# A change to a kernel

A Trainium2 kernel in raw Bass. Each change is traced through the code before it is run; then its result is given, and at the end why.

## The inputs

From the reference program:

~~~python
kernel_name = 'mk_prb_d1_jaxref_r8_2dfa84'
_drawn_inputs = setup_inputs
def setup_inputs(seed: int=0):
    np.random.seed(seed)
    _w = jnp.asarray
    def _L0_attn_setup():
        import jax, jax.numpy as jnp
        import numpy as np
        D_INNER, DT_RANK, D_STATE = (256, 64, 16)
        B_SZ, L = (2, 128)
        key = jax.random.key(seed)
        ks = jax.random.split(key, 4)
        x = jax.random.normal(ks[0], (B_SZ, L, D_INNER), dtype=jnp.float32)
        W_xproj = jax.random.normal(ks[1], (DT_RANK + 2 * D_STATE, D_INNER), dtype=jnp.float32) * (1.0 / np.sqrt(D_INNER))
        W_dt = jax.random.normal(ks[2], (D_INNER, DT_RANK), dtype=jnp.float32) * (1.0 / np.sqrt(DT_RANK))
        b_dt = jax.random.normal(ks[3], (D_INNER,), dtype=jnp.float32) * 0.01
        A_log = jnp.log(jnp.broadcast_to(jnp.arange(1, D_STATE + 1, dtype=jnp.float32), (D_INNER, D_STATE)))
        D = jnp.ones((D_INNER,), dtype=jnp.float32)
        return {'x': x, 'W_xproj': W_xproj, 'W_dt': W_dt, 'b_dt': b_dt, 'A_log': A_log, 'D': D}
    _L0_attn_in = _L0_attn_setup()
    def _L0_ffn_setup():
        import jax, jax.numpy as jnp
        import numpy as np
        B, S, H = (2, 128, 256)
        E, K = (8, 2)
        F = 176
        FS = 704
        NORM_TOPK = False
        def _swiglu(x, wg, wu, wd):
            return jax.nn.silu(x @ wg) * (x @ wu) @ wd
        key = jax.random.key(seed)
        ks = jax.random.split(key, 9)
        s = 0.02
        return {'hidden_states': jax.random.normal(ks[0], (B, S, H), dtype=jnp.float32), 'Wr': jax.random.normal(ks[1], (H, E), dtype=jnp.float32) * s, 'Wg': jax.random.normal(ks[2], (E, H, F), dtype=jnp.float32) * s, 'Wu': jax.random.normal(ks[3], (E, H, F), dtype=jnp.float32) * s, 'Wd': jax.random.normal(ks[4], (E, F, H), dtype=jnp.float32) * s, 'Sg': jax.random.normal(ks[5], (H, FS), dtype=jnp.float32) * s, 'Su': jax.random.normal(ks[6], (H, FS), dtype=jnp.float32) * s, 'Sd': jax.random.normal(ks[7], (FS, H), dtype=jnp.float32) * s, 'Wsg': jax.random.normal(ks[8], (H, 1), dtype=jnp.float32) * s}
    _L0_ffn_in = _L0_ffn_setup()
    _d = {'L0_attn_x': _L0_attn_in['x'], 'L0_attn_W_xproj': _L0_attn_in['W_xproj'], 'L0_attn_W_dt': _L0_attn_in['W_dt'], 'L0_attn_b_dt': _L0_attn_in['b_dt'], 'L0_attn_A_log': _L0_attn_in['A_log'], 'L0_attn_D': _L0_attn_in['D'], 'L0_ffn_Wr': _L0_ffn_in['Wr'], 'L0_ffn_Wg': _L0_ffn_in['Wg'], 'L0_ffn_Wu': _L0_ffn_in['Wu'], 'L0_ffn_Wd': _L0_ffn_in['Wd'], 'L0_ffn_Sg': _L0_ffn_in['Sg'], 'L0_ffn_Su': _L0_ffn_in['Su'], 'L0_ffn_Sd': _L0_ffn_in['Sd'], 'L0_ffn_Wsg': _L0_ffn_in['Wsg']}
    _x0 = _d['L0_attn_x']
    _d['L0_attn_x'] = jax.random.normal(jax.random.fold_in(jax.random.key(seed), 1), (2, 512, 256), dtype=_x0.dtype)
    del _x0
    return _d
def setup_inputs(seed=0):
    import zlib
    import numpy as np
    out = dict(_drawn_inputs(seed))
    spreads = {'L0_attn_D': (1.0, 0.6)}
    factors = {'L0_attn_b_dt': 36.513,
     'L0_ffn_Wr': 8.0,
     'L0_ffn_Wg': 8.0,
     'L0_ffn_Wu': 8.0,
     'L0_ffn_Wd': 8.0,
     'L0_ffn_Sg': 8.0,
     'L0_ffn_Su': 8.0,
     'L0_ffn_Sd': 8.0,
     'L0_ffn_Wsg': 8.0}
    for name, (base, spread) in spreads.items():
        noise = np.random.default_rng([zlib.crc32(name.encode()), seed]).standard_normal(out[name].shape)
        drawn = base * np.exp(spread * noise) if base else spread * noise
        out[name] = jnp.asarray(drawn.astype(out[name].dtype))
    for name, factor in factors.items():
        out[name] = (out[name] * factor).astype(out[name].dtype)
    return out
~~~

## The kernel

This version passes the check below. Parts that the changes do not touch are left out, as marked.

~~~python
from contextlib import ExitStack
import concourse.bass as bass
from concourse import mybir
ALU = mybir.AluOpType
ACT = mybir.ActivationFunctionType
AX = mybir.AxisListType
F32 = mybir.dt.float32
F32R = mybir.dt.float32r
BF16 = mybir.dt.bfloat16
P = 128
NB = 2
L = 512
H = 256
KC = H // P
TB = L // P
NT = NB * TB
R = 64
N = 16
# ... lines 19 to 21 left out
F = FS + E * FE
TAIL = F - N * P
TOPK = 2
EPS = 1e-5
# ... lines 26 to 31 stand in the diff
    with ctx:
        def sb(name, shape, dt=F32):
            return ctx.enter_context(nc.sbuf_tensor(name, shape, dt))
        def sem(name):
            return ctx.enter_context(nc.semaphore(name))
        def sems(name, n):
            return [sem(f"{name}{k}") for k in range(n)]
        ps = ctx.enter_context(nc.psum_tensor("ps", [P, 8, 512], F32))
        xt = sb("xt", [P, NT, H])
        xn = sb("xn", [P, NT, H])
        yacc = sb("yacc", [P, NT, H])
        xnT = sb("xnT", [P, KC, NB * L])
        xh = sb("xh", [P, KC, NB * L], F32R)
        xl = sb("xl", [P, KC, NB * L], F32R)
        delta = sb("delta", [P, KC, NB * L])
        u = sb("u", [P, KC, NB * L])
        soft = sb("soft", [P, KC, NB * L])
        dtr = sb("dtr", [R, NB, L])
        wsm_s = sb("wsm_s", [P, KC, SM])
        wdel_s = sb("wdel_s", [P, KC, R])
# ... lines 52 to 59 stand in the diff
        sel = sb("sel", [SK, N * P + F], BF16)
# ... lines 61 to 67 stand in the diff
        sm = sb("sm", [P, NT, SM])
        rmx = sb("rmx", [P, NT])
        lg = sb("lg", [P, NT, E + 1])
# ... lines 71 to 76 left out
        zt = sb("zt", [P, NT, PARTS, STP])
        raw = sb("raw", [SK, NB, 2, L])
        stack = sb("stack", [SK, NB, 2, L], BF16)
        mid = sb("mid", [SK, L], BF16)
        rest = sb("rest", [SK, L])
        bb = sb("bb", [P, 2, L])
        bx = sb("bx", [P, 2, KC, L])
        h = sb("h", [P, 2, KC, L])
        th = sb("th", [P, 2, L])
        us = sb("us", [P, 2, L])
        cb = sb("cb", [P, 2, L])
        ag = sb("ag", [P, 2, L])
        hid = sb("hid", [P, 2, L])
        wg_r = sb("wg_r", [P, 2, 2, KC, P])
        wg_h = sb("wg_h", [P, 2, 2, KC, P], F32R)
        wg_l = sb("wg_l", [P, 2, 2, KC, P], F32R)
        wd_r = sb("wd_r", [P, 2, H])
        x_in = sems("x_in", NB)
        con_in, wsm_in, wdel_in, wb_in, wdt_in = map(sem, ("con_in", "wsm_in", "wdel_in", "wb_in", "wdt_in"))
        bdt_in, alog_in, dsk_in, sel_in = map(sem, ("bdt_in", "alog_in", "dsk_in", "sel_in"))
        wg_in = sems("wg_in", 2)
        wd_in = sems("wd_in", 2)
        stored = sem("stored")
        dve_chain = sem("dve_chain")
# ... lines 101 to 109 stand in the diff
        xl_ready = sem("xl_ready")
        sm_ps = sem("sm_ps")
        dtr_ps = sem("dtr_ps")
        dtr_ready = sem("dtr_ready")
        rb_ps = sem("rb_ps")
        rb_ready = sem("rb_ready")
        z_ps = sem("z_ps")
        z_abs = sem("z_abs")
        z_pos = sem("z_pos")
# ... lines 119 to 125 stand in the diff
        eg_ready = sem("eg_ready")
        zt_ready = sem("zt_ready")
        zt_ps = sem("zt_ps")
        rc_ready = sem("rc_ready")
        sm_copied = sem("sm_copied")
        stack_b = sem("stack_b")
        stack_c = sem("stack_c")
        b_ps = sem("b_ps")
        b_copied = sem("b_copied")
        bx_ready = sem("bx_ready")
        c_ps = sem("c_ps")
        c_copied = sem("c_copied")
        dA_ready = sem("dA_ready")
        scanned = sem("scanned")
# ... lines 140 to 145 stand in the diff
        tanh_ready = sem("tanh_ready")
        us_ready = sem("us_ready")
        ag_ready = sem("ag_ready")
        q_ready = sem("q_ready")
# ... lines 150 to 156 stand in the diff
            return slice(TB * b, TB * b + TB)
        def tokens(b):
            return slice(L * b, L * b + L)
        def state(b, n0, i):
            return N * b + n0 + 2 * i
        def chunk(b, n0, i):
            return (N + 1) * b + n0 + 2 * i
        def chunk_slot(b, n0):
            return ((N + 1) * b + n0) % 2
        def chunk_use(b, n0, i):
            return ((N + 1) * b + n0) // 2 + i + 1
        def after(b, n0):
# ... lines 169 to 175 stand in the diff
            with eng.Fori(0, N // 2 - 2) as i:
                step(b, 2, i)
                step(b, 3, i)
            for n0 in range(N - 2, N + 1):
                step(b, n0, 0)
                between(b, n0)
        block = ctx.enter_context(nc.Block())
        @block.sync
        def _(sp):
            xv = x.rearrange("(t p) d -> p t d", p=P)
            ov = out.rearrange("(t p) d -> p t d", p=P)
# ... lines 187 to 202 stand in the diff
                    src = wgu[bass.ds(n, 1)].rearrange("a p g k f -> (a p) g k f")
                    sp.dma_start(wg_r[:, slot, :, :, :], src).then_inc(wg_in[slot], 16)
                if not first:
                    sp.wait_ge(down_done, m - 1)
                if n0 == N:
                    sp.dma_start(wd_r[0:TAIL, slot, :], wd[N * P:F, :]).then_inc(wd_in[slot], 16)
                else:
                    sp.dma_start(wd_r[:, slot, :], wd[bass.ds(n * P, P), :]).then_inc(wd_in[slot], 16)
            def store(b):
                for k in range(2):
                    t = slice(TB * b + 2 * k, TB * b + 2 * k + 2)
# ... lines 214 to 325 stand in the diff
                act.wait_ge(z_abs, KC * (b + 1))
                act.activation(c, c, ACT.Exp, scale=-1.0).then_inc(act_chain, 1)
            def soft_log(b):
                c = soft[:, :, tokens(b)]
                act.wait_ge(act_chain, b + 1)
                act.activation(c, c, ACT.Ln, bias=1.0).then_inc(soft_ready, 1)
# ... lines 332 to 366 stand in the diff
                    act.wait_ge(delta_ready, b + 1)
                if b == 0 and n0 == 0:
                    act.wait_ge(A_ready, 1)
                else:
                    act.wait_ge(scanned, KC * (s - 1) + kc + 1)
                n = n0 + 2 * i
                act.activation(ps[:, DA + kc, :], delta[:, kc, tokens(b)], ACT.Exp,
                               scale=A[:, bass.ds(kc * N + n, 1)]).then_inc(dA_ready, 1)
# ... lines 375 to 412 stand in the diff
        def _(dve):
            chain = [0]
            def link(ins):
                chain[0] += 1
# ... lines 417 to 422 stand in the diff
                link(last)
# ... lines 424 to 441 stand in the diff
                link(dve.tensor_tensor(rest[:, :], r, s, ALU.subtract))
                link(dve.tensor_copy(mid[:, :], rest[:, :]))
                dve.tensor_copy(s[STP:2 * STP, :], mid[STP:2 * STP, :])
                dve.tensor_tensor(s[2 * STP:SK, :], rest[2 * STP:SK, :], mid[2 * STP:SK, :], ALU.subtract)\
                   .then_inc(done, 1)
                dve.wait_ge(done, b + 1)
# ... lines 448 to 454 stand in the diff
                dve.wait_ge(soft_ready, b + 1)
                dve.wait_ge(z_pos, KC * (b + 1))
                dve.tensor_tensor(delta[:, :, c], delta[:, :, c], soft[:, :, c], ALU.add).then_inc(delta_ready, 1)
            def logits(b):
                t = tiles(b)
                dve.wait_ge(sm_ps, TB * (b + 1))
                dve.tensor_copy(sm[:, t, :], ps[:, SMALL[b], 0:TB * SMP]
                                .rearrange("p (t c) -> p t c", c=SMP)[:, :, 0:SM]).then_inc(sm_copied, 1)
                dve.wait_ge(sm_copied, b + 1)
# ... lines 464 to 466 left out
                dve.tensor_scalar(lg[:, t, E], sm[:, t, SM_G], -1.0, 80.0, ALU.mult, ALU.min).then_inc(lg_ready, 1)
# ... lines 468 to 488 left out
            def low_w(b, n0, i):
                m, slot = chunk(b, n0, i), chunk_slot(b, n0)
                w = slice(0, rows_of(n0))
# ... lines 492 to 556 stand in the diff
                for k in range(2):
                    t = slice(TB * b + 2 * k, TB * b + 2 * k + 2)
                    dve.tensor_tensor(yacc[:, t, :], yacc[:, t, :], acc[:, 2 * k:2 * k + 2, :], ALU.add)\
                       .then_inc(y_final, 1)
            def step(b, n0, i):
# ... lines 562 to 584 stand in the diff
        @block.tensor
# ... lines 586 to 611 stand in the diff
                    t = TB * b + j
                    for kc in range(KC):
                        last = pe.matmul(ps[:, SMALL[b], SMP * j:SMP * j + SM], xnT[:, kc, t * P:(t + 1) * P],
                                         wsm_s[:, kc, :], start=kc == 0, stop=kc == KC - 1)
                    last.then_inc(sm_ps, 1)
            def turn_weights(b, bank):
                pe.wait_ge(zt_ready, b + 1)
                for j in range(TB):
                    last = pe.transpose(ps[0:SK, bank, j * P:(j + 1) * P],
# ... lines 621 to 643 stand in the diff
                s, slot = state(b, n0, i), n0 % 2
# ... lines 645 to 647 left out
                else:
                    pe.wait_ge(y_added, s)
# ... lines 650 to 652 left out
                last.then_inc(hT_ready, 1)
            def project(b, n0, which):
                slot = chunk_slot(b, n0)
                bank, done = ((GB, g_ready), (UB, u_ready))[which]
                c = tokens(b)
                for kc in range(KC):
                    for k, (w, xs) in enumerate(((wg_h, xh), (wg_h, xl), (wg_l, xh))):
# ... lines 660 to 727 stand in the diff
def kernel(L0_attn_x, L0_attn_W_xproj, L0_attn_W_dt, L0_attn_b_dt, L0_attn_A_log, L0_attn_D, L0_ffn_Wr,
# ... lines 729 to 733 left out
    def f(a):
        return np.asarray(a)
# ... lines 736 to 744 left out
    selectors = (np.arange(SK)[:, None] % STP == picked[None, :]).astype(ml_dtypes.bfloat16)
    arrays = {
# ... lines 747 to 751 left out
        "wdel": wx[:R].T.reshape(KC, P, R).transpose(1, 0, 2),
        "wb": np.tile(wx[R:], (PARTS, 1)).T.reshape(KC, P, SK).transpose(1, 0, 2),
# ... lines 754 to 760 stand in the diff
    arrays = {k: np.ascontiguousarray(v) for k, v in arrays.items()}
# ... lines 762 to 768 left out
~~~

## The check

Each version is built for the chip and then run in the instruction-level simulator with its race detector on. The run must end, and the outputs must be finite and agree with the reference within bounds. A version can fail by a data race, a semaphore race, a deadlock, NaN or inf, wrong values, a read of memory that it has not written, or a refusal by the build. The simulator fills memory that was never written with NaN and refuses most reads of bytes that still belong to an earlier tile. The race detector takes semaphore waits and drains, with what follows from them, as order. Queue order serves between TensorE's matmuls and transposes, except in the row-tile case below; on another engine it does not order a compute instruction's write after an earlier compute instruction's read, whatever the distance. It also counts as data races, when nothing orders them, two engines on one PSUM bank and 32-partition quadrant, reads included; two matmuls from different row tiles of one tiling mode into one bank and quadrant; and two Pool instructions in which different Q7 cores both read or both write the same 16 partitions, the cores being counted from each operand's start partition. A wait on an engine's compute instruction covers its earlier compute instructions. Most reads of SBUF or PSUM bytes last written under another tensor's name are refused, padding included.

## Change 1, to the kernel above

~~~diff
--- before.py
+++ after.py
@@ -26,6 +26,7 @@
 SM_R, SM_G, SM_C, SM, SMP = 0, E, E + 1, E + 1 + N, 32
 PARTS, STP = 3, 32
 SK = PARTS * STP
+WARM = 16
 DA, HT, GB, UB, ACC = 0, 2, 4, 5, 6
 def build(nc, x, wgu, wgu_tail, wd, wsm, wdel, wb, wdt, bdt, alog, dskip, consts, selectors, out):
     ctx = ExitStack()
@@ -52,8 +53,10 @@
         wb_s = sb("wb_s", [P, KC, SK])
         wdt_s = sb("wdt_s", [R, KC, P])
         bdt_s = sb("bdt_s", [P, KC])
+        dsk_s = sb("dsk_s", [P, KC])
         A = sb("A", [P, KC * N])
-        dsk = sb("dsk", [P, H])
+        dd = sb("dd", [P, KC, P])
+        warm = sb("warm", [P, L], BF16)
         con = sb("con", [P, P + E * E])
         ident = con[:, 0:P]
         lower = con[:, P:P + E * E].rearrange("p (a b) -> p a b", a=E)
@@ -61,7 +64,7 @@
         stats = sb("stats", [P, NT, 6])
         mv = sb("mv", [P, NT, 2])
         ve = sb("ve", [P, NT])
-        sd = sb("sd", [P, NT])
+        ln_v = sb("ln_v", [P, TB])
         rs = sb("rs", [P, NT])
         rt = sb("rt", [P, NT])
         nm = sb("nm", [P, NT])
@@ -101,9 +104,11 @@
         act_chain = sem("act_chain")
         pool_chain = sem("pool_chain")
         ve_ready = sem("ve_ready")
-        sd_ready = sem("sd_ready")
+        root_ready = sem("root_ready")
+        lnv_ready = sem("lnv_ready")
         nm_ready = sem("nm_ready")
-        xn_ready = sems("xn_ready", NB)
+        xn_dve = sem("xn_dve")
+        xn_act = sem("xn_act")
         xnT_ps = sem("xnT_ps")
         xnT_ready = sems("xnT_ready", KC)
         xh_ready = sem("xh_ready")
@@ -119,7 +124,9 @@
         soft_ready = sem("soft_ready")
         delta_ready = sem("delta_ready")
         u_written = sems("u_written", NB)
-        yinit_ready = sem("yinit_ready")
+        dd_ready = sem("dd_ready")
+        warm_ready = sem("warm_ready")
+        zt_zero = sem("zt_zero")
         A_exp = sem("A_exp")
         A_ready = sem("A_ready")
         lg_ready = sem("lg_ready")
@@ -140,6 +147,7 @@
         hT_ready = sem("hT_ready")
         y_added = sem("y_added")
         wh_ready = sem("wh_ready")
+        wl_first = sems("wl_first", 2)
         wl_ready = sem("wl_ready")
         g_ready = sem("g_ready")
         u_ready = sem("u_ready")
@@ -150,7 +158,8 @@
         hid_ready = sem("hid_ready")
         down_done = sem("down_done")
         y_final = sem("y_final")
-        SMALL = (UB, ACC + 1)
+        TURNED, FULL = (0, HT), (0, HT)
+        LOW, SMALL, RAWB = (GB, HT), (UB, ACC + 1), (ACC, ACC)
         hT = ps[:, HT:HT + 2, :].rearrange("p a (j d) -> p (a j) d", d=H)
         acc = ps[:, ACC:ACC + 2, :].rearrange("p a (j d) -> p (a j) d", d=H)
         def tiles(b):
@@ -169,7 +178,7 @@
             return (b, n0 + 1) if n0 < N else (b + 1, 0)
         def rows_of(n0):
             return P if n0 < N else TAIL
-        def steps(eng, b, step, between):
+        def steps(eng, b, step, between=lambda b, n0: None):
             for n0 in range(2):
                 step(b, n0, 0)
                 between(b, n0)
@@ -187,16 +196,17 @@
             sp.dma_start(xt[:, tiles(0), :], xv[:, tiles(0), :]).then_inc(x_in[0], 16)
             sp.dma_start(con[:, :], consts).then_inc(con_in, 16)
             sp.dma_start(wdel_s[:, :, :], wdel).then_inc(wdel_in, 16)
-            sp.dma_start(xt[:, tiles(1), :], xv[:, tiles(1), :]).then_inc(x_in[1], 16)
+            sp.dma_start(wsm_s[:, :, :], wsm).then_inc(wsm_in, 16)
             sp.dma_start(wb_s[:, :, :], wb).then_inc(wb_in, 16)
             sp.dma_start(wdt_s[:, :, :], wdt).then_inc(wdt_in, 16)
-            sp.dma_start(wsm_s[:, :, :], wsm).then_inc(wsm_in, 16)
             def load(b, n0, i):
                 m, slot = chunk(b, n0, i), chunk_slot(b, n0)
                 n = n0 + 2 * i
                 first = b == 0 and n0 < 2
-                if not first:
-                    sp.wait_ge(wl_ready, m - 1)
+                if b == 0 and n0 in (2, 3):
+                    sp.wait_ge(wl_first[slot], 1)
+                elif not first:
+                    sp.wait_ge(wl_ready, m - 3)
                 if n0 == N:
                     sp.dma_start(wg_r[:, slot, :, :, 0:TAIL], wgu_tail).then_inc(wg_in[slot], 16)
                 else:
@@ -214,112 +224,113 @@
                     sp.wait_ge(y_final, 2 * b + k + 1)
                     sp.dma_start(ov[:, t, :], yacc[:, t, :]).then_inc(stored, 16)
             for b in range(NB):
-                load(b, 0, 0)
-                load(b, 1, 0)
-                with sp.Fori(0, N // 2 - 1) as i:
-                    load(b, 2, i)
-                    load(b, 3, i)
+                for n0 in range(4):
+                    load(b, n0, 0)
+                    if b == 0 and n0 == 0:
+                        sp.dma_start(xt[:, tiles(1), :], xv[:, tiles(1), :]).then_inc(x_in[1], 16)
+                with sp.Fori(0, N // 2 - 2) as i:
+                    load(b, 4, i)
+                    load(b, 5, i)
                 load(b, N, 0)
             for b in range(NB):
                 store(b)
             sp.wait_ge(stored, 16 * 2 * NB)
         @block.gpsimd
         def _(pool):
-            chain = [0]
-            def link(ins):
-                chain[0] += 1
-                ins.then_inc(pool_chain, 1)
-                pool.wait_ge(pool_chain, chain[0])
-            def start_y(b):
-                t = tiles(b)
-                for s in xn_ready if b else xn_ready[:1]:
-                    pool.wait_ge(s, TB)
-                link(pool.tensor_tensor(yacc[:, t, :], xn[:, t, :], dsk[:, None, :].to_broadcast([P, TB, H]),
-                                        ALU.mult))
-                pool.tensor_tensor(yacc[:, t, :], yacc[:, t, :], xt[:, t, :], ALU.add).then_inc(yinit_ready, 1)
             def low_x(b):
                 c = tokens(b)
                 pool.wait_ge(xh_ready, b + 1)
                 pool.tensor_tensor(xl[:, :, c], xnT[:, :, c], xh[:, :, c].bitcast(F32), ALU.subtract)\
                     .then_inc(xl_ready, 1)
-            pool.wait_ge(dsk_in, 16)
-            start_y(0)
-            low_x(0)
-            start_y(1)
-            low_x(1)
+            def low_w(n0):
+                pool.wait_ge(wh_ready, n0 + 1)
+                pool.tensor_tensor(wg_l[:, n0, :, :, :], wg_r[:, n0, :, :, :],
+                                   wg_h[:, n0, :, :, :].bitcast(F32), ALU.subtract).then_inc(wl_first[n0], 1)
+            def drift(b):
+                c = tokens(b)
+                pool.wait_ge(delta_ready, b + 1)
+                pool.tensor_tensor(u[:, :, c], delta[:, :, c], xnT[:, :, c], ALU.mult).then_inc(u_written[b], 1)
             def drive(b, n0, i):
                 s = state(b, n0, i)
                 slot = n0 % 2
                 pool.wait_ge(b_copied, s + 1)
-                if b == 0 and n0 < 2:
-                    pool.wait_ge(u_written[0], 1)
-                else:
+                if not (b == 0 and n0 < 2):
                     pool.wait_ge(scanned, KC * (s - 1))
-                if b and n0 == 0:
+                if n0 == 0:
                     pool.wait_ge(u_written[b], 1)
                 bs = bb[:, slot, :]
                 pool.tensor_tensor(bx[:, slot, :, :], u[:, :, tokens(b)],
                                    bs[:, None, :].to_broadcast([P, KC, L]), ALU.mult).then_inc(bx_ready, 1)
-            def hidden(b, n0, i):
-                m, slot = chunk(b, n0, i), chunk_slot(b, n0)
-                r = slice(0, rows_of(n0))
+            def weigh(b, n0, i):
+                m, slot, r = chunk(b, n0, i), chunk_slot(b, n0), rows_of(n0)
                 pool.wait_ge(us_ready, m + 1)
                 pool.wait_ge(c_copied, m + 1)
-                pool.tensor_tensor(us[r, slot, :], us[r, slot, :], cb[r, slot, :], ALU.mult).then_inc(q_ready, 1)
+                pool.tensor_tensor(us[0:r, slot, :], us[0:r, slot, :], cb[0:r, slot, :], ALU.mult)\
+                    .then_inc(q_ready, 1)
+            def hidden(b, n0, i):
+                m, slot, r = chunk(b, n0, i), chunk_slot(b, n0), rows_of(n0)
                 pool.wait_ge(q_ready, m + 1)
                 pool.wait_ge(ag_ready, m + 1)
-                if not (b == 0 and n0 == 0):
+                if not (b == 0 and n0 < 2):
                     pool.wait_ge(down_done, m - 1)
-                pool.tensor_tensor(hid[r, slot, :], ag[r, slot, :], us[r, slot, :], ALU.mult).then_inc(hid_ready, 1)
+                pool.tensor_tensor(hid[0:r, slot, :], ag[0:r, slot, :], us[0:r, slot, :], ALU.mult)\
+                    .then_inc(hid_ready, 1)
             def step(b, n0, i):
                 nb, nn = after(b, n0)
+                weigh(b, n0, i)
                 if nn < N and nb < NB:
                     drive(nb, nn, i)
                 hidden(b, n0, i)
             def between(b, n0):
-                if b + 1 < NB and n0 == N - 1:
-                    c = tokens(b + 1)
-                    pool.wait_ge(delta_ready, b + 2)
-                    pool.tensor_tensor(u[:, :, c], delta[:, :, c], xnT[:, :, c], ALU.mult)\
-                        .then_inc(u_written[b + 1], 1)
+                if b + 1 < NB and n0 == N - 2:
+                    drift(b + 1)
+            pool.memset(warm[:, :], 0.0).then_inc(warm_ready, 1)
+            pool.memset(zt[:, :, :, :], 0.0).then_inc(zt_zero, 1)
+            low_w(0)
+            low_w(1)
+            low_x(0)
+            drift(0)
             drive(0, 0, 0)
+            low_x(1)
             for b in range(NB):
                 steps(pool, b, step, between)
         @block.scalar
         def _(act):
+            act.dma_start(A[:, :], alog).then_inc(alog_in, 16)
             act.dma_start(bdt_s[:, :], bdt).then_inc(bdt_in, 16)
-            act.dma_start(A[:, :], alog).then_inc(alog_in, 16)
-            act.dma_start(dsk[:, :], dskip[None, :].to_broadcast([P, H])).then_inc(dsk_in, 16)
-            for b in range(NB):
-                act.wait_ge(ve_ready, b + 1)
-                act.activation(sd[:, tiles(b)], ve[:, tiles(b)], ACT.Sqrt).then_inc(sd_ready, 1)
-            act.dma_start(sel[:, :], selectors).then_inc(sel_in, 16)
-            act.wait_ge(alog_in, 16)
-            act.activation(A[:, :], A[:, :], ACT.Exp).then_inc(A_exp, 1)
+            act.dma_start(dsk_s[:, :], dskip).then_inc(dsk_in, 16)
+            def normalise(b):
+                act.wait_ge(nm_ready, b + 1)
+                for t in range(TB * b + 2, TB * b + 4):
+                    act.activation(xn[:, t, :], xt[:, t, :], ACT.Identity, bias=nm[:, t:t + 1], scale=rs[:, t:t + 1])\
+                       .then_inc(xn_act, 1)
             def turned_x(b):
                 act.wait_ge(xnT_ps, b + 1)
-                act.activation(xnT[:, 1, tokens(b)], ps[:, 2 * b + 1, :], ACT.Copy).then_inc(xnT_ready[1], 1)
+                act.activation(xnT[:, 1, tokens(b)], ps[:, TURNED[b] + 1, :], ACT.Copy).then_inc(xnT_ready[1], 1)
             def low_rank(b):
                 act.wait_ge(dtr_ps, b + 1)
-                act.activation(dtr[:, b, :], ps[0:R, 4 + b, :], ACT.Copy).then_inc(dtr_ready, 1)
+                act.activation(dtr[:, b, :], ps[0:R, LOW[b], :], ACT.Copy).then_inc(dtr_ready, 1)
             def high_x(b):
                 for kc in range(KC):
                     act.wait_ge(xnT_ready[kc], b + 1)
                 act.activation(xh[:, :, tokens(b)], xnT[:, :, tokens(b)], ACT.Copy).then_inc(xh_ready, 1)
             def raw_b(b):
                 act.wait_ge(rb_ps, b + 1)
-                act.activation(raw[:, b, 0, :], ps[0:SK, ACC + b, :], ACT.Copy).then_inc(rb_ready, 1)
+                act.activation(raw[:, b, 0, :], ps[0:SK, RAWB[b], :], ACT.Copy).then_inc(rb_ready, 1)
+            def raw_c(b, bank):
+                act.wait_ge(zt_ps, b + 1)
+                act.activation(raw[:, b, 1, :], ps[0:SK, bank, :], ACT.Copy).then_inc(rc_ready, 1)
             def high_w(b, n0, i):
                 m, slot = chunk(b, n0, i), chunk_slot(b, n0)
                 w = slice(0, rows_of(n0))
                 act.wait_ge(wg_in[slot], 16 * chunk_use(b, n0, i))
                 if not (b == 0 and n0 < 2):
-                    act.wait_ge(u_ready, m - 1)
+                    act.wait_ge(g_ready, m - 1)
                 act.activation(wg_h[:, slot, :, :, w], wg_r[:, slot, :, :, w], ACT.Copy).then_inc(wh_ready, 1)
             def soft_abs(b):
                 act.wait_ge(z_ps, b + 1)
                 for kc in range(KC):
-                    act.activation(soft[:, kc, tokens(b)], ps[:, 2 * b + kc, :], ACT.Abs,
+                    act.activation(soft[:, kc, tokens(b)], ps[:, FULL[b] + kc, :], ACT.Abs,
                                    bias=bdt_s[:, kc:kc + 1]).then_inc(z_abs, 1)
             def soft_exp(b):
                 c = soft[:, :, tokens(b)]
@@ -332,35 +343,12 @@
             def router_exp(b):
                 act.wait_ge(lg_ready, b + 1)
                 act.activation(eg[:, tiles(b), :], lg[:, tiles(b), :], ACT.Exp).then_inc(eg_ready, 1)
-            turned_x(0)
-            high_x(0)
-            low_rank(0)
-            raw_b(0)
-            act.wait_ge(nm_ready, 1)
-            for t in range(TB, NT):
-                act.activation(xn[:, t, :], xt[:, t, :], ACT.Identity, bias=nm[:, t:t + 1], scale=rs[:, t:t + 1])\
-                   .then_inc(xn_ready[1], 1)
-            act.wait_ge(bdt_in, 16)
-            soft_abs(0)
-            soft_exp(0)
-            soft_log(0)
-            turned_x(1)
-            high_w(0, 0, 0)
-            high_x(1)
-            low_rank(1)
-            raw_b(1)
-            soft_abs(1)
-            soft_exp(1)
-            router_exp(0)
-            high_w(0, 1, 0)
-            act.wait_ge(zt_ps, 1)
-            act.activation(raw[:, 0, 1, :], ps[0:SK, ACC, :], ACT.Copy).then_inc(rc_ready, 1)
             def b_copy(b, n0, i):
                 s = state(b, n0, i)
                 act.wait_ge(b_ps, s + 1)
-                if not (b == 0 and n0 == 0):
+                if not (b == 0 and n0 < 2):
                     act.wait_ge(bx_ready, s - 1)
-                act.activation(bb[:, n0 % 2, :], ps[:, GB, :], ACT.Copy).then_inc(b_copied, 1)
+                act.activation(bb[:, n0 % 2, :], ps[:, UB, :], ACT.Copy).then_inc(b_copied, 1)
             def decay(b, n0, i, kc):
                 s = state(b, n0, i)
                 if n0 == 0:
@@ -375,38 +363,82 @@
             def c_copy(b, n0, i):
                 m, slot, r = chunk(b, n0, i), chunk_slot(b, n0), rows_of(n0)
                 act.wait_ge(c_ps, m + 1)
-                if not (b == 0 and n0 == 0):
+                if not (b == 0 and n0 < 2):
                     act.wait_ge(q_ready, m - 1)
                 act.activation(cb[0:r, slot, :], ps[0:r, UB, :], ACT.Copy).then_inc(c_copied, 1)
-            def gate_up(b, n0, i):
+            def halve_up(b, n0, i):
+                m, slot, r = chunk(b, n0, i), chunk_slot(b, n0), rows_of(n0)
+                act.wait_ge(u_ready, m + 1)
+                if not (b == 0 and n0 < 2):
+                    act.wait_ge(hid_ready, m - 1)
+                act.activation(us[0:r, slot, :], ps[0:r, UB, :], ACT.Copy, scale=0.5).then_inc(us_ready, 1)
+            def tanh(b, n0, i):
                 m, slot, r = chunk(b, n0, i), chunk_slot(b, n0), rows_of(n0)
                 act.wait_ge(g_ready, m + 1)
-                if not (b == 0 and n0 == 0):
+                if not (b == 0 and n0 < 2):
                     act.wait_ge(ag_ready, m - 1)
                 act.activation(th[0:r, slot, :], ps[0:r, GB, :], ACT.Tanh, scale=0.5).then_inc(tanh_ready, 1)
-                act.wait_ge(u_ready, m + 1)
-                if not (b == 0 and n0 == 0):
-                    act.wait_ge(hid_ready, m - 1)
-                act.activation(us[0:r, slot, :], ps[0:r, UB, :], ACT.Copy, scale=0.5).then_inc(us_ready, 1)
             def step(b, n0, i):
                 nb, nn = after(b, n0)
-                if nn < N and nb < NB:
+                scans = nn < N and nb < NB
+                if b == 0 and n0 == 0:
                     b_copy(nb, nn, i)
-                if n0 < N:
+                    c_copy(b, n0, i)
                     for kc in range(KC):
-                        decay(b, n0, i, kc)
-                c_copy(b, n0, i)
-                if nb < NB and not (b == 0 and n0 == 0):
+                        decay(nb, nn, i, kc)
+                    c_copy(nb, nn, i)
+                    return
+                if nb < NB:
                     high_w(nb, nn, i)
-                gate_up(b, n0, i)
+                halve_up(b, n0, i)
+                if scans:
+                    decay(nb, nn, i, 0)
+                tanh(b, n0, i)
+                if scans:
+                    b_copy(nb, nn, i)
+                    decay(nb, nn, i, 1)
+                if nb < NB:
+                    c_copy(nb, nn, i)
             def between(b, n0):
-                if b + 1 < NB and n0 == 0:
+                if b + 1 < NB and n0 == 1:
                     router_exp(b + 1)
                 if b + 1 < NB and n0 == N - 2:
                     soft_log(b + 1)
-                    act.wait_ge(zt_ps, b + 2)
-                    act.activation(raw[:, b + 1, 1, :], ps[0:SK, UB, :], ACT.Copy).then_inc(rc_ready, 1)
+                    raw_c(b + 1, GB)
+            act.wait_ge(ve_ready, 1)
+            act.activation(rs[:, tiles(0)], ve[:, tiles(0)], ACT.Sqrt).then_inc(root_ready, 1)
+            high_w(0, 0, 0)
+            normalise(0)
+            act.wait_ge(alog_in, 16)
+            act.activation(A[:, :], A[:, :], ACT.Exp).then_inc(A_exp, 1)
+            turned_x(0)
+            high_x(0)
+            low_rank(0)
+            raw_b(0)
+            act.dma_start(sel[:, :], selectors).then_inc(sel_in, 16)
+            act.wait_ge(bdt_in, 16)
+            router_exp(0)
+            soft_abs(0)
+            soft_exp(0)
+            high_w(0, 1, 0)
+            act.wait_ge(ve_ready, 2)
+            act.activation(ln_v[:, :], ve[:, tiles(1)], ACT.Ln).then_inc(lnv_ready, 1)
+            soft_log(0)
+            act.wait_ge(lnv_ready, 1)
+            act.activation(rs[:, tiles(1)], ln_v[:, :], ACT.Exp, scale=-0.5).then_inc(root_ready, 1)
+            normalise(1)
+            halve_up(0, 0, 0)
+            tanh(0, 0, 0)
             b_copy(0, 0, 0)
+            for kc in range(KC):
+                decay(0, 0, 0, kc)
+            turned_x(1)
+            high_x(1)
+            low_rank(1)
+            raw_b(1)
+            soft_abs(1)
+            soft_exp(1)
+            raw_c(0, ACC)
             for b in range(NB):
                 steps(act, b, step, between)
         @block.vector
@@ -417,6 +449,7 @@
                 ins.then_inc(dve_chain, 1)
                 dve.wait_ge(dve_chain, chain[0])
             def moments(b):
+                t = tiles(b)
                 dve.wait_ge(x_in[b], 16)
                 for k in range(TB * b, TB * b + TB):
                     last = dve.bn_stats(stats[:, k, :], xt[:, k, :])
@@ -424,18 +457,25 @@
                 for k in range(TB * b, TB * b + TB):
                     last = dve.bn_aggr(mv[:, k, :], stats[:, k, :])
                 link(last)
-                dve.tensor_scalar(ve[:, tiles(b)], mv[:, tiles(b), 1], EPS, None, ALU.add).then_inc(ve_ready, 1)
+                dve.tensor_scalar(ve[:, t], mv[:, t, 1], EPS, None, ALU.add).then_inc(ve_ready, 1)
             def roots(b):
                 t = tiles(b)
-                dve.wait_ge(sd_ready, b + 1)
-                link(dve.reciprocal(rs[:, t], sd[:, t]))
+                dve.wait_ge(root_ready, b + 1)
+                if b == 0:
+                    link(dve.reciprocal(rs[:, t], rs[:, t]))
                 link(dve.tensor_tensor(rt[:, t], rs[:, t], rs[:, t], ALU.mult))
                 link(dve.tensor_tensor(rt[:, t], rt[:, t], ve[:, t], ALU.mult))
                 link(dve.tensor_scalar(rt[:, t], rt[:, t], -0.5, 1.5, ALU.mult, ALU.add))
                 link(dve.tensor_tensor(rs[:, t], rs[:, t], rt[:, t], ALU.mult))
+                dve.scalar_tensor_tensor(nm[:, t], mv[:, t, 0], -1.0, rs[:, t], ALU.mult, ALU.mult)\
+                   .then_inc(nm_ready, 1)
+            def normalise(b):
+                for k in range(TB * b, TB * b + 2):
+                    dve.tensor_scalar(xn[:, k, :], xt[:, k, :], mv[:, k, 0:1], rs[:, k:k + 1],
+                                      ALU.subtract, ALU.mult).then_inc(xn_dve, 1)
             def turned_x(b):
                 dve.wait_ge(xnT_ps, b + 1)
-                dve.tensor_copy(xnT[:, 0, tokens(b)], ps[:, 2 * b, :]).then_inc(xnT_ready[0], 1)
+                dve.tensor_copy(xnT[:, 0, tokens(b)], ps[:, TURNED[b], :]).then_inc(xnT_ready[0], 1)
             def cut(b, which, done):
                 r, s = raw[:, b, which, :], stack[:, b, which, :]
                 link(dve.tensor_copy(s, r))
@@ -448,7 +488,7 @@
             def positive(b):
                 for kc in range(KC):
                     dve.wait_ge(z_abs, KC * b + kc + 1)
-                    dve.tensor_scalar(delta[:, kc, tokens(b)], ps[:, 2 * b + kc, :], bdt_s[:, kc:kc + 1], 0.0,
+                    dve.tensor_scalar(delta[:, kc, tokens(b)], ps[:, FULL[b] + kc, :], bdt_s[:, kc:kc + 1], 0.0,
                                       ALU.add, ALU.max).then_inc(z_pos, 1)
             def make_delta(b):
                 c = tokens(b)
@@ -492,65 +532,34 @@
                 dve.wait_ge(wh_ready, m + 1)
                 dve.tensor_tensor(wg_l[:, slot, :, :, w], wg_r[:, slot, :, :, w],
                                   wg_h[:, slot, :, :, w].bitcast(F32), ALU.subtract).then_inc(wl_ready, 1)
-            link(dve.memset(zt[:, :, :, :], 0.0))
-            moments(0)
-            roots(0)
-            for k in range(TB):
-                dve.tensor_scalar(xn[:, k, :], xt[:, k, :], mv[:, k, 0:1], rs[:, k:k + 1],
-                                  ALU.subtract, ALU.mult).then_inc(xn_ready[0], 1)
-            moments(1)
-            turned_x(0)
-            roots(1)
-            dve.scalar_tensor_tensor(nm[:, tiles(1)], mv[:, tiles(1), 0], -1.0, rs[:, tiles(1)],
-                                     ALU.mult, ALU.mult).then_inc(nm_ready, 1)
-            dve.wait_ge(A_exp, 1)
-            dve.tensor_scalar(A[:, :], A[:, :], -1.0, None, ALU.mult).then_inc(A_ready, 1)
-            dve.wait_ge(rb_ready, 1)
-            cut(0, 0, stack_b)
-            dve.wait_ge(bdt_in, 16)
-            positive(0)
-            turned_x(1)
-            make_delta(0)
-            dve.wait_ge(delta_ready, 1)
-            dve.tensor_tensor(u[:, :, tokens(0)], delta[:, :, tokens(0)], xnT[:, :, tokens(0)], ALU.mult)\
-               .then_inc(u_written[0], 1)
-            low_w(0, 0, 0)
-            logits(0)
-            logits(1)
-            positive(1)
-            route(0)
-            low_w(0, 1, 0)
-            dve.wait_ge(rc_ready, 1)
-            cut(0, 1, stack_c)
-            def add_y(b, n0, i):
-                s = state(b, n0, i)
-                n = n0 + 2 * i
-                dve.wait_ge(hT_ready, s + 1)
-                if n0 == 0:
-                    dve.wait_ge(yinit_ready, b + 1)
-                if not (b == 0 and n0 == 0):
-                    dve.wait_ge(y_added, s)
-                for j in range(TB):
-                    t = TB * b + j
-                    last = dve.scalar_tensor_tensor(yacc[:, t, :], hT[:, j, :], sm[:, t, bass.ds(SM_C + n, 1)],
-                                                    yacc[:, t, :], ALU.mult, ALU.add)
-                last.then_inc(y_added, 1)
-            def silu(b, n0, i):
-                m, slot, r = chunk(b, n0, i), chunk_slot(b, n0), rows_of(n0)
-                dve.wait_ge(tanh_ready, m + 1)
-                if not (b == 0 and n0 == 0):
-                    dve.wait_ge(hid_ready, m - 1)
-                dve.scalar_tensor_tensor(ag[0:r, slot, :], th[0:r, slot, :], 1.0, ps[0:r, GB, :],
-                                         ALU.add, ALU.mult).then_inc(ag_ready, 1)
             def scan(b, n0, i):
                 s, slot = state(b, n0, i), n0 % 2
                 dve.wait_ge(bx_ready, s + 1)
-                if not (b == 0 and n0 == 0):
+                if not (b == 0 and n0 < 2):
                     dve.wait_ge(hT_ready, s - 1)
                 for kc in range(KC):
                     dve.wait_ge(dA_ready, KC * s + kc + 1)
                     dve.tensor_tensor_scan(h[:, slot, kc, :], ps[:, DA + kc, :], bx[:, slot, kc, :], 0.0,
                                            ALU.mult, ALU.add).then_inc(scanned, 1)
+            def add_y(b, n0, i):
+                s = state(b, n0, i)
+                n = n0 + 2 * i
+                dve.wait_ge(hT_ready, s + 1)
+                if n0 > 0:
+                    dve.wait_ge(y_added, s)
+                before = xt if n0 == 0 else yacc
+                for j in range(TB):
+                    t = TB * b + j
+                    last = dve.scalar_tensor_tensor(yacc[:, t, :], hT[:, j, :], sm[:, t, bass.ds(SM_C + n, 1)],
+                                                    before[:, t, :], ALU.mult, ALU.add)
+                last.then_inc(y_added, 1)
+            def silu(b, n0, i):
+                m, slot, r = chunk(b, n0, i), chunk_slot(b, n0), rows_of(n0)
+                dve.wait_ge(tanh_ready, m + 1)
+                if not (b == 0 and n0 < 2):
+                    dve.wait_ge(hid_ready, m - 1)
+                dve.scalar_tensor_tensor(ag[0:r, slot, :], th[0:r, slot, :], 1.0, ps[0:r, GB, :],
+                                         ALU.add, ALU.mult).then_inc(ag_ready, 1)
             def finish(b):
                 dve.wait_ge(y_added, N * (b + 1))
                 dve.wait_ge(down_done, (N + 1) * (b + 1))
@@ -562,23 +571,53 @@
                 nb, nn = after(b, n0)
                 if n0 < N:
                     scan(b, n0, i)
+                if b == 0 and n0 == 0:
+                    return
                 if n0 > 0:
                     add_y(b, n0 - 1, i)
-                if nb < NB and not (b == 0 and n0 == 0):
+                if nb < NB:
                     low_w(nb, nn, i)
                 silu(b, n0, i)
             def between(b, n0):
                 if b and n0 == 0:
                     finish(b - 1)
                 if b + 1 < NB and n0 == 1:
-                    route(b + 1)
+                    logits(b + 1)
                 if b + 1 < NB and n0 == N - 2:
                     dve.wait_ge(rb_ready, b + 2)
                     cut(b + 1, 0, stack_b)
+                    route(b + 1)
+                    make_delta(b + 1)
                 if b + 1 < NB and n0 == N - 1:
-                    make_delta(b + 1)
                     dve.wait_ge(rc_ready, b + 2)
                     cut(b + 1, 1, stack_c)
+            moments(0)
+            roots(0)
+            normalise(0)
+            dve.wait_ge(con_in, 16)
+            dve.wait_ge(dsk_in, 16)
+            for kc in range(KC):
+                last = dve.tensor_scalar(dd[:, kc, :], ident, dsk_s[:, kc:kc + 1], None, ALU.mult)
+            last.then_inc(dd_ready, 1)
+            turned_x(0)
+            moments(1)
+            dve.wait_ge(A_exp, 1)
+            dve.tensor_scalar(A[:, :], A[:, :], -1.0, None, ALU.mult).then_inc(A_ready, 1)
+            logits(0)
+            dve.wait_ge(bdt_in, 16)
+            dve.wait_ge(rb_ready, 1)
+            positive(0)
+            cut(0, 0, stack_b)
+            roots(1)
+            normalise(1)
+            dve.wait_ge(zt_zero, 1)
+            make_delta(0)
+            route(0)
+            turned_x(1)
+            silu(0, 0, 0)
+            dve.wait_ge(rc_ready, 1)
+            cut(0, 1, stack_c)
+            positive(1)
             for b in range(NB):
                 steps(dve, b, step, between)
             finish(NB - 1)
@@ -586,26 +625,31 @@
         def _(pe):
             def turn_x(b):
                 for j in range(TB):
-                    pe.wait_ge(xn_ready[b], j + 1)
+                    if j < 2:
+                        pe.wait_ge(xn_dve, 2 * b + j + 1)
+                    else:
+                        pe.wait_ge(xn_act, 2 * b + j - 1)
                     for kc in range(KC):
-                        last = pe.transpose(ps[:, 2 * b + kc, j * P:(j + 1) * P],
+                        last = pe.transpose(ps[:, TURNED[b] + kc, j * P:(j + 1) * P],
                                             xn[:, TB * b + j, kc * P:(kc + 1) * P], ident)
                 last.then_inc(xnT_ps, 1)
             def low_rank(b):
                 for kc in range(KC):
                     pe.wait_ge(xnT_ready[kc], b + 1)
-                    last = pe.matmul(ps[0:R, 4 + b, :], wdel_s[:, kc, :], xnT[:, kc, tokens(b)],
+                    last = pe.matmul(ps[0:R, LOW[b], :], wdel_s[:, kc, :], xnT[:, kc, tokens(b)],
                                      start=kc == 0, stop=kc == KC - 1)
                 last.then_inc(dtr_ps, 1)
             def raw_b(b):
+                if b:
+                    pe.wait_ge(rb_ready, b)
                 for kc in range(KC):
-                    last = pe.matmul(ps[0:SK, ACC + b, :], wb_s[:, kc, :], xnT[:, kc, tokens(b)],
+                    last = pe.matmul(ps[0:SK, RAWB[b], :], wb_s[:, kc, :], xnT[:, kc, tokens(b)],
                                      start=kc == 0, stop=kc == KC - 1)
                 last.then_inc(rb_ps, 1)
             def full_rank(b):
                 pe.wait_ge(dtr_ready, b + 1)
                 for kc in range(KC):
-                    last = pe.matmul(ps[:, 2 * b + kc, :], wdt_s[:, kc, :], dtr[:, b, :], start=True, stop=True)
+                    last = pe.matmul(ps[:, FULL[b] + kc, :], wdt_s[:, kc, :], dtr[:, b, :], start=True, stop=True)
                 last.then_inc(z_ps, 1)
             def small(b):
                 for j in range(TB):
@@ -621,23 +665,15 @@
                                         zt[:, TB * b + j, :, :].rearrange("p a c -> p (a c)"), ident)
                 last.then_inc(zt_ps, 1)
             def spread_b(b, n0, i):
-                n, m = n0 + 2 * i, chunk(b, n0, i) - 1
+                n = n0 + 2 * i
                 if n0 == 0:
                     pe.wait_ge(stack_b, b + 1)
-                if b == 0 and n0 == 0:
-                    pe.wait_ge(sel_in, 16)
-                elif b == 0 and n0 == 1:
-                    pe.wait_ge(b_copied, 1)
-                else:
-                    pe.wait_ge(ag_ready, m)
-                pe.matmul(ps[:, GB, :], sel[:, bass.ds(n * P, P)], stack[:, b, 0, :],
+                pe.matmul(ps[:, UB, :], sel[:, bass.ds(n * P, P)], stack[:, b, 0, :],
                           start=True, stop=True).then_inc(b_ps, 1)
             def spread_c(b, n0, i):
-                m, n, r = chunk(b, n0, i), n0 + 2 * i, rows_of(n0)
+                n, r = n0 + 2 * i, rows_of(n0)
                 if n0 == 0:
                     pe.wait_ge(stack_c, b + 1)
-                if not (b == 0 and n0 == 0):
-                    pe.wait_ge(us_ready, m)
                 pe.matmul(ps[0:r, UB, :], sel[:, bass.ds(N * P + n * P, r)], stack[:, b, 1, :],
                           start=True, stop=True).then_inc(c_ps, 1)
             def turn_h(b, n0, i):
@@ -660,68 +696,97 @@
                         last = pe.matmul(ps[:, bank, :], w[:, slot, which, kc, :], xs[:, kc, c],
                                          start=kc == 0 and k == 0, stop=kc == KC - 1 and k == 2)
                 last.then_inc(done, 1)
-            def down(b, n0, i):
-                m, slot, r = chunk(b, n0, i), chunk_slot(b, n0), rows_of(n0)
-                first = n0 == 0
-                pe.wait_ge(hid_ready, m + 1)
-                pe.wait_ge(wd_in[slot], 16 * chunk_use(b, n0, i))
-                if first and b:
+            def skip(b):
+                if b:
                     pe.wait_ge(y_final, 2 * b)
-                if first and not b:
+                else:
+                    pe.wait_ge(dd_ready, 1)
                     pe.wait_ge(rb_ready, NB)
                     pe.wait_ge(rc_ready, 1)
                     pe.wait_ge(sm_copied, NB)
                 for j in range(TB):
+                    for kc in range(KC):
+                        pe.matmul(acc[:, j, kc * P:(kc + 1) * P], xnT[:, kc, (TB * b + j) * P:(TB * b + j + 1) * P],
+                                  dd[:, kc, :], start=kc == 0 and j % 2 == 0, stop=True, skip_group_check=True)
+            def down(b, n0, i):
+                m, slot, r = chunk(b, n0, i), chunk_slot(b, n0), rows_of(n0)
+                pe.wait_ge(hid_ready, m + 1)
+                pe.wait_ge(wd_in[slot], 16 * chunk_use(b, n0, i))
+                for j in range(TB):
                     last = pe.matmul(acc[:, j, :], hid[0:r, slot, j * P:(j + 1) * P], wd_r[0:r, slot, :],
-                                     start=first and j % 2 == 0, stop=True, skip_group_check=True)
+                                     start=False, stop=True, skip_group_check=True)
                 last.then_inc(down_done, 1)
-            def step(b, n0, i):
-                m, s = chunk(b, n0, i), state(b, n0, i)
-                nb, nn = after(b, n0)
-                if nn < N and nb < NB:
-                    spread_b(nb, nn, i)
-                if n0 > 0:
-                    turn_h(b, n0 - 1, i)
-                spread_c(b, n0, i)
-                if nn < N and nb < NB:
-                    pe.wait_ge(b_copied, state(nb, nn, i) + 1)
-                else:
-                    pe.wait_ge(ag_ready, m)
+            def up_gate(b, n0, i):
+                m, slot = chunk(b, n0, i), chunk_slot(b, n0)
                 if n0 == 0:
                     pe.wait_ge(xl_ready, b + 1)
-                pe.wait_ge(wl_ready, m + 1)
+                if b == 0 and n0 < 2:
+                    pe.wait_ge(wl_first[slot], 1)
+                else:
+                    pe.wait_ge(wl_ready, m - 1)
+                project(b, n0, 1)
+                if not (b == 0 and n0 == 0):
+                    pe.wait_ge(ag_ready, m)
                 project(b, n0, 0)
-                if n0 > 0:
-                    down(b, n0 - 1, i)
-                elif b:
-                    down(b - 1, N, 0)
-                pe.wait_ge(c_copied, m + 1)
-                project(b, n0, 1)
+            def step(b, n0, i):
+                m = chunk(b, n0, i)
+                nb, nn = after(b, n0)
+                scans = nn < N and nb < NB
+                if not (b == 0 and n0 == 0):
+                    pe.wait_ge(c_copied, m + 1)
+                    up_gate(b, n0, i)
+                    pe.wait_ge(us_ready, m + 1)
+                    if scans:
+                        spread_b(nb, nn, i)
+                    if n0 > 0:
+                        if b and n0 == 1:
+                            skip(b)
+                        down(b, n0 - 1, i)
+                    else:
+                        down(b - 1, N, 0)
+                    if nb < NB:
+                        if scans:
+                            pe.wait_ge(b_copied, state(nb, nn, i) + 1)
+                        spread_c(nb, nn, i)
+                if n0 < N:
+                    turn_h(b, n0, i)
             def between(b, n0):
                 if b + 1 < NB and n0 == N - 2:
-                    pe.wait_ge(us_ready, chunk(b, n0, 0) + 1)
-                    turn_weights(b + 1, UB)
+                    pe.wait_ge(ag_ready, chunk(b, n0, 0) + 1)
+                    turn_weights(b + 1, GB)
                     pe.wait_ge(rc_ready, b + 2)
+            pe.wait_ge(warm_ready, 1)
+            for k in range(WARM):
+                pe.matmul(ps[:, ACC + 1, :], warm[:, 0:P], warm[:, :], start=True, stop=True)
             pe.wait_ge(con_in, 16)
             turn_x(0)
             pe.wait_ge(wdel_in, 16)
             low_rank(0)
+            pe.wait_ge(wsm_in, 16)
+            small(0)
             pe.wait_ge(wb_in, 16)
             raw_b(0)
             pe.wait_ge(wdt_in, 16)
             full_rank(0)
+            pe.wait_ge(sm_copied, 1)
+            up_gate(0, 0, 0)
             turn_x(1)
+            pe.wait_ge(sel_in, 16)
+            pe.wait_ge(us_ready, 1)
+            spread_b(0, 0, 0)
             low_rank(1)
+            small(1)
             raw_b(1)
-            pe.wait_ge(wsm_in, 16)
-            pe.wait_ge(dtr_ready, 2)
-            small(0)
+            pe.wait_ge(b_copied, 1)
+            spread_b(0, 1, 0)
             full_rank(1)
             pe.wait_ge(rb_ready, 2)
-            small(1)
-            spread_b(0, 0, 0)
-            pe.wait_ge(rb_ready, 1)
             turn_weights(0, ACC)
+            skip(0)
+            pe.wait_ge(b_copied, 2)
+            spread_c(0, 0, 0)
+            pe.wait_ge(c_copied, 1)
+            spread_c(0, 1, 0)
             for b in range(NB):
                 steps(pe, b, step, between)
             down(NB - 1, N, 0)
@@ -754,7 +819,7 @@
         "wdt": f(L0_attn_W_dt).T.reshape(R, KC, P),
         "bdt": f(L0_attn_b_dt).reshape(KC, P).T,
         "alog": f(L0_attn_A_log).reshape(KC, P, N).transpose(1, 0, 2).reshape(P, KC * N),
-        "dskip": f(L0_attn_D),
+        "dskip": f(L0_attn_D).reshape(KC, P).T,
         "consts": consts,
         "selectors": selectors,
     }
~~~

### Trace

1. The diff in order.
 - Constants and buffers: `WARM`, `dsk_s`, `dd`, `warm`, `ln_v` are added; `dsk` and `sd` go.
 - Semaphores: `root_ready`, `lnv_ready`, `xn_dve`, `xn_act`, `dd_ready`, `warm_ready`, `zt_zero` and `wl_first` are added; `sd_ready`, `xn_ready` and `yinit_ready` go.
 - Banks: `TURNED` and `FULL` start at banks 0 and 2, `LOW` is (4, 2), `SMALL` (5, 7), `RAWB` (6, 6).
 - SP: four loads per batch come before the loop, the wait on `wl_first` is new, and the one on `wl_ready` goes from `m - 1` to `m - 3`.
 - Pool: memsets, two early `low_w`, `drift`, `weigh`.
 - ScalarE: the preamble and `step` are reordered; b goes through `UB`.
 - VectorE: `dd` is built, `add_y` starts from `xt`, and `logits(1)` moves into `between`.
 - TensorE: `skip` is added, `project` order is swapped, and the preamble and `step` are reordered.
 - Host: `dskip` is reshaped to [P, KC].

2. Weight loads. Chunks 0 and 1 are split on Pool (`wl_first[n0]`), chunks from 2 on VectorE, so chunk m leaves `wl_ready` at m-1. TensorE waits `wl_ready, m - 1`, which matches. The load of chunk 4 into slot 0 waits `wl_ready, 1`, meaning chunk 2 has been split. The middle chunk 10 waits 7, which is chunk 8. The loop of 6 trips gives states 4 to 15, then `load(b, N, 0)`; for b=1 the last is m=33 waiting 30, which is chunk 31. These counts agree.

3. Preamble banks on TensorE. `warm` is set to zero by Pool before `warm_ready`, and 16 matmuls go to bank 7. `turn_x(0)` fills banks 0 and 1. `low_rank(0)` takes bank 4, `small(0)` bank 5, `raw_b(0)` bank 6. `full_rank(0)` reuses banks 0 and 1; both `xnT_ready` counters have been waited for in `low_rank(0)`, so the copies out of them are over. `up_gate(0, 0, 0)` writes bank 5 after `pe.wait_ge(sm_copied, 1)`, and bank 4 after `dtr_ready` 1 in `full_rank(0)`. Does anything still read these? No: each has one reader and that reader's semaphore is waited for.

4. Second half of that preamble. `turn_x(1)` fills banks 2 and 3. `spread_b(0, 0, 0)` writes bank 5 after `us_ready` 1. `low_rank(1)` writes bank 2 after both copies of the turned x. `small(1)` writes bank 7, after the warm matmuls in TensorE order. `raw_b(1)` writes bank 6 after `rb_ready` 1. `spread_b(0, 1, 0)` follows `b_copied` 1. `full_rank(1)` follows `dtr_ready` 2. `turn_weights(0, ACC)` follows `rb_ready` 2. No bank conflict shows.

5. Normalisation. ScalarE writes `rs` by `Sqrt` for batch 0 and by `Ln` then `Exp` with scale -0.5 for batch 1; VectorE takes the reciprocal only for b == 0, then refines. Does ScalarE's `normalise` read `rs` too early? It waits `nm_ready, b + 1`, incremented by the VectorE instruction after the linked refinement. Closed. `dd` is written from `ident` and `dsk_s` after `con_in` and `dsk_in`; `zt` is zeroed by Pool before `dve.wait_ge(zt_zero, 1)`.

6. Next comes `skip(0)`, placed after `turn_weights(0, ACC)` and before any `step`. For b = 0 its waits are `dd_ready` 1, `rb_ready` NB = 2, `rc_ready` 1 and `pe.wait_ge(sm_copied, NB)`, so `sm_copied` must reach 2. Who gives the second increment? The printed incrementer is the `tensor_copy` in `logits(b)`, once per call, followed there by `dve.wait_ge(sm_copied, b + 1)`, which agrees with one increment per call.

7. Where does `logits(1)` run now? The old preamble had `logits(0)` and `logits(1)` side by side. The new VectorE preamble has `logits(0)` only. The other call is in `between`: `if b + 1 < NB and n0 == 1: logits(b + 1)`. `steps` calls `step(b, n0, 0)` and then `between(b, n0)`, so VectorE reaches `logits(1)` only after `step(0, 0, 0)` and `step(0, 1, 0)`.

8. Can VectorE finish `step(0, 1, 0)` while TensorE sits in `skip(0)`? Step (0, 0): `scan` needs `bx_ready` 1 (Pool's preamble `drive(0, 0, 0)`) and `dA_ready` 1 and 2 (ScalarE's preamble `decay(0, 0, 0, kc)`), and then returns. Step (0, 1): `scan(0, 1, 0)` needs `bx_ready` 2 and `dA_ready` 3 and 4. Pool gives `bx_ready` 2 in `drive(0, 1, 0)`, which follows `weigh(0, 0, 0)`, which waits `c_copied, 1`. ScalarE gives `c_copied` 1 in `c_copy(0, 0, 0)`, which waits `c_ps, 1`. TensorE gives `c_ps` 1 in `spread_c(0, 0, 0)`, two lines after `skip(0)`.

9. The loop is thus closed: `skip(0)` waits for `logits(1)`; `logits(1)` waits behind `scan(0, 1, 0)`; that waits for Pool; Pool waits for ScalarE; ScalarE waits for TensorE, which is in `skip(0)`. A second tie exists: `add_y(0, 0, 0)` in the same VectorE step waits `hT_ready, 1`, and the only `hT_ready` increment is in `turn_h`, called from TensorE's `step`. Also ScalarE's `step(0, 0)` places `c_copy(0, 0, 0)` before `decay(0, 1, ...)`, so `dA_ready` 3 is blocked as well.

10. Could an unseen line lift `sm_copied`? The lines left out of `logits` and `route` lie on VectorE; a further increment there would upset the `b + 1` count of `logits(1)`, and with one in `logits` the old `sm_copied, NB` wait would have stopped guarding bank 7. The printed lines give one increment per call. The Trainium skill states that engines have their own instruction streams and meet only at semaphores, and its page on hangs names unsatisfiable waits as a cause; nothing else would let TensorE past.

11. Does something fail before that? SBUF growth is about 1 KiB per partition (`dd` takes the place of `dsk`, `warm` adds 1 KiB), against 16 KiB nowhere formed in full here. Operands are ordinary: Pool touches SBUF only, and `skip` multiplies fp32 by fp32. `halve_up(0, 0, 0)` reads bank 5 before `spread_b` overwrites it, by `us_ready`; `silu(0, 0, 0)` reads bank 4 after `tanh_ready`; the `decay` writes to banks 0 and 1 follow `delta_ready` 1, which itself follows `z_pos`. No race was found before the stall.

12. Weighing: the cycle of steps 6 to 9 does not depend on timing, since every link is a wait or a queue position. Every schedule reaches it, right after the preamble, so the forecast is that TensorE, VectorE, ScalarE and Pool stop on each other with `sm_copied` at 1.

Verdict before the run: it deadlocks (chance of passing: 3 in 100).

### Result

The version deadlocked.

~~~text
DeadlockException: Deadlock detected!
simulate(): machine quiescent with 43 timeline(s) still parked — deadlock:
  core 0 I-1473: parked on SemWait { wait: SyncWait { sync_type: semaphore, id: 152, ant_name: Some("sm_copied"), wait_mode: sem_ge_imm, wait_value: Some(2), wait_reg: None }, receive_overhead_ns: 29 }
  core 0 I-219: parked on SemWait { wait: SyncWait { sync_type: semaphore, id: 159, ant_name: Some("c_copied"), wait_mode: sem_ge_imm, wait_value: Some(1), wait_reg: None }, receive_overhead_ns: 35 }
  core 0 I-466: parked on SemWait { wait: SyncWait { sync_type: semaphore, id: 158, ant_name: Some("c_ps"), wait_mode: sem_ge_imm, wait_value: Some(1), wait_reg: None }, receive_overhead_ns: 8 }
[cut]
~~~

## Trying a fix

Steps 6 to 9 found this: TensorE is parked on `sm_copied` 2 in `skip(0)`, Pool on `c_copied` 1, ScalarE on `c_ps` 1; the message is cut after these. `skip(0)` must come after TensorE has fed VectorE's step (0, 1), yet before `down(0, 0, 0)`.

~~~diff
--- before.py
+++ after.py
@@ -740,5 +740,5 @@
                         spread_b(nb, nn, i)
                     if n0 > 0:
-                        if b and n0 == 1:
+                        if n0 == 1:
                             skip(b)
                         down(b, n0 - 1, i)
@@ -783,5 +783,4 @@
             pe.wait_ge(rb_ready, 2)
             turn_weights(0, ACC)
-            skip(0)
             pe.wait_ge(b_copied, 2)
             spread_c(0, 0, 0)
~~~

TensorE now issues both `spread_c` calls, `turn_h(0, 0, 0)` and `up_gate(0, 1, 0)` before `skip(0)`, so VectorE can finish step (0, 1) and run `logits(1)`. Bank 7 stays guarded by `sm_copied` 2, and `skip(0)` still starts the accumulation ahead of the first `down`. The remaining risk is a later fault that the stall hid, or a left-out wait in `turn_h`; the printed counts of the later steps agree. Chance of passing: 85 in 100.

The patched version passed the check.

The run confirms that the circular wait is gone; on a chip the version was not run. The patch cures the fault and keeps `logits(1)` in `between`; it gives up only the place of `skip(0)` in the preamble. Its two hunks ran only together. "`skip(0)` must come after" holds only while `logits(1)` stays there: `logits(1)` after `positive(1)` in VectorE's preamble is another place to mend, not run.

## Why change 1 failed

A wait may stand in an engine's queue only where the work that satisfies it needs nothing queued later on that engine. The rule comes from the code's waits, and the Trainium skill says engines run their own streams and meet only at semaphores; a chip would hang too. Before change 1 the same `sm_copied` wait stood in the first `down`, protected by `logits(1)` in the preamble.

The trace in hindsight. The forecast was right, for the right cause. Step 7 decided it by locating the second `sm_copied` increment behind `step(0, 1, 0)`; steps 8 and 9 closed the loop. One detail of step 4 is false but harmless: `low_rank(1)` waits for `xnT_ready[kc]` matmul by matmul, so its first write to bank 2 follows only the copy out of bank 2, not both copies; the other copy reads bank 3.

Step 10 rested on lines left out of `logits` and `route`; the parked wait shows that none of them brought `sm_copied` to 2. Step 11 left the SBUF total unformed, and its 16 KiB is not the limit: an SBUF partition holds 224 KiB, about 208 KiB of it usable. The run reached the simulator, so the space sufficed.

The second tie of step 9, `add_y` waiting for `hT_ready`, is gone in the patched version too, since `turn_h(0, 0, 0)` now comes before `skip(0)` on TensorE.

To carry over. When a change moves an increment later in its engine's queue, or a wait earlier, as change 1 did with `logits(1)` and with the `sm_copied` wait, follow what the increment needs through every engine and check that none of it is queued behind the wait.
